# A change to a kernel

A Trainium2 kernel in raw Bass. Each change is traced through the code before it is run; then its result is given, and at the end why.

## The inputs

The reference program's inputs, by name, type and shape:

~~~text
x: float32 [3125, 32]
src: int32 [50000]
dst: int32 [50000]
edge_attr_32: float32 [50000, 32]
edge_attr_4: float32 [50000, 4]
edge_weight1: float32 [50000, 1]
L0_gnn_W1: float32 [32, 64]
L0_gnn_b1: float32 [64]
L0_gnn_W2: float32 [64, 256]
L0_gnn_b2: float32 [256]
L0_gnn_si_w0: float32 [8, 8]
L0_gnn_si_w1: float32 [8, 8]
L1_gnn_Wl: float32 [3, 32, 256]
L1_gnn_bl: float32 [3, 256]
L1_gnn_Wr: float32 [3, 32, 256]
L1_gnn_br: float32 [3, 256]
L1_gnn_att: float32 [3, 8, 32]
L1_gnn_conv_bias: float32 [3, 32]
L1_gnn_bn_gamma: float32 [3, 32]
L1_gnn_bn_beta: float32 [3, 32]
~~~

## The kernel

This version passes the check below. Parts that the changes do not touch are left out, as marked.

~~~python
import concourse.bass as bass
from concourse import mybir
from contextlib import ExitStack
F32 = mybir.dt.float32
BF16 = mybir.dt.bfloat16
I32 = mybir.dt.int32
ALU = mybir.AluOpType
ACT = mybir.ActivationFunctionType
AX = mybir.AxisListType
P = 128
N, E, C = 3125, 50000, 32
NB = 25
NP = NB * P
REAL = N - (NB - 1) * P
CH = 16
J = 25
T = CH * J
EP = T * P
CE = J * P
H, HC = 8, 256
VW = HC + 2 * H
MW = C + 2
ST = 4
NS = T // ST
ITEMS = NS + NB - 1
# ... lines 26 to 30 left out
MUL, MLP = 8, 64
ALPHA = 0.25
C110 = 3.0 ** -0.5
SI = 8.0 ** -0.5
GATHER = 16
class Chain:
    def __init__(self, eng, sem):
        self.eng, self.sem, self.n, self.base = eng, sem, 0, None
    def value(self):
        return self.n if self.base is None else self.base + self.n
    def mark(self, ins):
        ins.then_inc(self.sem, 1)
        self.n += 1
        return self.value()
    def link(self, ins):
        self.mark(ins)
        self.eng.wait_ge(self.sem, self.value())
    def enter(self, i, start, per):
        self.out, self.per = self.n, per
# ... lines 50 to 53 left out
def build(nc, A, out):
    ctx = ExitStack()
    with ctx, nc.allow_non_contiguous_dma(reason="small vectors and list transposes"):
        def sb(name, shape, dt=F32):
            return ctx.enter_context(nc.sbuf_tensor(name, shape, dt))
# ... lines 59 to 62 left out
        ea32_pad = dram("ea32_pad", (EP, C))
        ea4_pad = dram("ea4_pad", (EP, 4))
        edge_rows = dram("edge_rows", (EP, EROW))
        table = dram("table", (NP, C))
        first_rows = dram("first_rows", (EP + NP, C))
# ... lines 68 to 72 left out
        ident = sb("ident", [P, P])
        ones = sb("ones", [P, P])
        iota_f = sb("iota_f", [P, P])
# ... lines 76 to 80 left out
        srcf, dstf = src_all[:, 0:T], dst_all[:, 0:T]
# ... lines 82 to 85 left out
        walk_t = sb("walk_t", [1, P], I32)
        walk_b = sb("walk_b", [1, P], I32)
        base128 = sb("base128", [P, P])
        xres = sb("xres", [P, NB, C])
        feat = sb("feat", [P, NB, C])
# ... lines 91 to 93 left out
        xsr = sb("xsr", [P, T, MW])
        pm = sb("pm", [P, T, 2 * H])
        ring = sb("ring", [P, 2, CH, 2 * C])
        gate = sb("gate", [P, 2])
        stage = sb("stage", [P, 2, 2 * CH], I32)
        work = sb("work", [P, 14000])
        logit = work[:, 8192:8192 + CE]
        SLOTS = 4
        slotV = work[:, 0:SLOTS * ST * VW].rearrange("p (s t w) -> p s t w", s=SLOTS, t=ST)
        slotO = work[:, SLOTS * ST * VW:SLOTS * ST * (VW + P)].rearrange("p (s t w) -> p s t w", s=SLOTS, t=ST)
        acc = work[:, 6400:6400 + NB * VW].rearrange("p (b w) -> p b w", b=NB)
        conv = work[:, 13200:13200 + NB * C].rearrange("p (b c) -> p b c", c=C)
        featT = work[0:C + 1, 0:NP]
        apart = sb("apart", [P, ITEMS, ST])
# ... lines 108 to 111 left out
        wz = sb("wz", [C + 1, HC])
        attb = sb("attb", [P, HC])
        attc = sb("attc", [P, 2])
        attp = sb("attp", [P, 2, P])
# ... lines 116 to 122 stand in the diff
        ea4 = sb("ea4", [P, T, 4])
        unsorted = sb("unsorted", [1, 1], I32)
        ps = ctx.enter_context(nc.psum_tensor("ps", [P, 8, 512], F32))
        psf = ps[:, :, :].rearrange("p a b -> p (a b)")
        XT = work[:, 0:2048].rearrange("p (s q e) -> p s q e", s=2, e=P)
# ... lines 128 to 140 stand in the diff
        class Phase:
            def __enter__(self):
# ... lines 143 to 145 left out
            def sem(self, name):
                self.sems.append(nc.alloc_semaphore(name=f"{name}_{names[0]}"))
                return self.sems[-1]
            def block(self):
                return self.ctx.enter_context(nc.Block())
            def __exit__(self, *a):
                self.ctx.close()
                nc.clear_and_free_semaphores(self.sems)
# ... lines 154 to 159 stand in the diff
            padi = small[0:1, 0:1024].bitcast(I32)
            minus, beyond = stage[0:1, 0, 0:1], stage[0:1, 0, 1:2]
# ... lines 162 to 175 left out
            def _(e):
# ... lines 177 to 183 left out
                v.memset(src_all[:, T:], 0.0)
                v.memset(dst_all[:, T:], 0.0)
                v.memset(xsr[:, :, :], 0.0)
                v.memset(ring[:, :, :, :], 0.0)
                v.memset(gate[:, :], 0.0).then_inc(s_pads, 1)
                v.memset(SAME[:, :, :, :], 0.0)
                ch.link(v.memset(xres[:, :, :], 0.0))
                v.memset(siw[:, :], 0.0).then_inc(s_pads, 1)
            @block.sync
            def _(e):
                e.wait_ge(s_pads, 5)
                e.wait_ge(s_c, 1)
                n = 0
                pads = EP - E
                e.dma_start(dst_pad[EP + 1:EP + 2].rearrange("(a n) -> a n", a=1), beyond).then_inc(s_dma, 16)
                e.dma_start(dst_pad[0:1].rearrange("(a n) -> a n", a=1), minus).then_inc(s_dma, 16)
                e.dma_start(dst_pad[1:E + 1], A["dst"]).then_inc(s_dma, 16)
                e.dma_start(src_pad[0:E], A["src"]).then_inc(s_dma, 16)
                n = 4
                for o in range(0, pads, 1024):
                    w = min(1024, pads - o)
                    e.dma_start(dst_pad[1 + E + o:1 + E + o + w].rearrange("(a n) -> a n", a=1), padi[:, 0:w]).then_inc(s_dma, 16)
# ... lines 206 to 237 stand in the diff
            here, after = (work[:, k * T:(k + 1) * T].bitcast(I32) for k in range(2))
            @block.sync
            def _(e):
                for k, a in enumerate((here, after)):
                    e.dma_start(a, dst_pad[1 + k:1 + k + EP].rearrange("(p n) -> p n", n=T)).then_inc(s_in, 16)
# ... lines 243 to 252 left out
            def _(e):
                e.wait_ge(s_c, 2)
                nc.tensor.matmul(ps[:, 0, 0:1], ones[:, :], small[:, 0:1], start=True, stop=True).then_inc(s_m, 1)
        with Phase() as ph:
# ... lines 257 to 282 left out
            def _(e):
                v = nc.vector
                flag = e.value_load(unsorted[0:1, 0:1], min_val=0, max_val=1)
                with e.If(flag > 0):
# ... lines 287 to 296 left out
                    with e.Fori(0, CH) as c:
# ... lines 298 to 306 left out
                        with e.Fori(0, T) as t:
# ... lines 308 to 310 left out
                            e.wait_ge(s_cmp, c * (2 * T) + 2 * t + 2)
# ... lines 312 to 316 left out
                    with e.Fori(1, T) as t:
                        e.wait_ge(s_gate, t)
                        e.wait_ge(s_row, 64 * t + 64)
                        v.tensor_copy(rank_i, rank[:, bass.ds(t, 1)]).then_inc(s_idx, 1)
            @block.sync
# ... lines 322 to 327 stand in the diff
                    with e.Fori(0, CH) as c:
                        e.wait_ge(s_th, c * 9 + 7)
                        e.dma_start(key_i, chunks[bass.ds(c, 1), :].rearrange("a n -> (a n)").partition_broadcast(P)).then_inc(s_k, 16)
                    tiles = dst_pad[1:EP + 1].rearrange("(t p a) -> t p a", p=P, a=1)
# ... lines 332 to 334 left out
                    def load_row(t):
                        for lo, hi, a in ((0, 1, tiles), (1, 2, srcs), (2, 6, attr4), (6, 6 + C, attr32)):
                            to = row[:, lo:hi].bitcast(I32) if hi <= 2 else row[:, lo:hi]
                            at = bass.ds(t, 1) if not isinstance(t, int) else slice(t, t + 1)
# ... lines 339 to 346 left out
                    for o in range(0, EP, CE):
                        e.dma_start(dst_pad[1 + o:1 + o + CE].rearrange("(n a) -> n a", a=1), rows_i[o:o + CE, 0:1]).then_inc(s_back, 16)
                        e.dma_start(src_pad[o:o + CE].rearrange("(n a) -> n a", a=1), rows_i[o:o + CE, 1:2]).then_inc(s_back, 16)
                        e.dma_start(ea4_pad[o:o + CE, :], edge_rows[o:o + CE, 2:6]).then_inc(s_back, 16)
                        e.dma_start(ea32_pad[o:o + CE, :], edge_rows[o:o + CE, 6:6 + C]).then_inc(s_back, 16)
                        n += 4
                    e.wait_ge(s_back, 16 * n)
        TR = T // 4
# ... lines 355 to 361 stand in the diff
            rowsf = [logit[0:TR, (3 + k) * 512:(4 + k) * 512] for k in range(3)] + [work[0:TR, 7112:7624]]
            before = small[:, 404:404 + T]
# ... lines 364 to 370 left out
            def _(e):
# ... lines 372 to 380 stand in the diff
                e.wait_ge(s_w, 33)
                e.dma_start(pm[0:1, 0:8, :].rearrange("p a b -> p (a b)"), walk_d[0:1, :]).then_inc(s_w, 16)
                e.dma_start(pm[0:1, 8:16, :].rearrange("p a b -> p (a b)"), walk_d[1:2, :]).then_inc(s_w, 16)
                e.dma_start(base128[:, :], row_bcast(walk_d[1, :])).then_inc(s_w, 16)
# ... lines 385 to 390 stand in the diff
            def _(e):
                e.iota(place_i, pattern=[[P, T]], base=0, channel_multiplier=1).then_inc(s_e, 1)
            @block.scalar
            def _(e):
                e.wait_ge(s_same, 1)
                e.dma_start(same_d, same[0:P:H, :]).then_inc(s_same_out, 16)
            @block.vector
            def _(e):
# ... lines 399 to 403 left out
                v.memset(small[:, 1000:1001], 0.0).then_inc(s_conv, 1)
                ch.link(v.tensor_scalar(lastd, lastd, 7, None, ALU.arith_shift_right))
                ch.link(v.tensor_copy(key, lastd))
                ch.link(v.tensor_tensor(key, key, iota_f[:, 0:NS], ALU.add))
                ch.link(v.tensor_scalar(cmpk, key, part_f[:, 0:1], None, ALU.is_lt))
# ... lines 409 to 415 stand in the diff
                ch.link(v.tensor_tensor(work[:, 0:CE], repf[:, 1:CE + 1], repf[:, 0:CE], ALU.not_equal))
# ... lines 417 to 421 left out
                v.memset(small[:, 1001:1002], 0.0).then_inc(s_w, 1)
                e.wait_ge(s_t, 4)
# ... lines 424 to 438 left out
            def _(e):
                e.wait_ge(s_conv, 1)
                for k in range(4):
                    for b in range(4):
                        last = nc.tensor.transpose(psf[:, k * 512 + b * TR:k * 512 + (b + 1) * TR],
                                                   rowsf[k][:, b * P:(b + 1) * P], ident[0:TR, 0:TR])
                    last.then_inc(s_t, 1)
        def layer_norm_relu(src, dst):
            with Phase() as ph:
                s_c, s_q = ph.sem("dve_step"), ph.sem("root")
# ... lines 449 to 467 left out
                def _(e):
                    e.wait_ge(s_c, 6)
                    nc.scalar.activation(var, var, ACT.Sqrt).then_inc(s_q, 1)
        def turn_features():
            with Phase() as ph:
                s_t = ph.sem("turned")
                s_e = ph.sem("copied")
# ... lines 475 to 477 left out
                def _(e):
                    nc.vector.memset(featT[C:C + 1, :], 1.0)
                @block.tensor
                def _(e):
                    for g, w in groups:
                        for b in range(w):
                            last = nc.tensor.transpose(ps[0:C, g // 4, b * P:(b + 1) * P], feat[:, g + b, :], ident[:, :])
                        last.then_inc(s_t, 1)
                @block.scalar
                def _(e):
                    for g, w in groups:
                        e.wait_ge(s_t, g // 4 + 1)
                        nc.scalar.activation(featT[0:C, g * P:(g + w) * P], ps[0:C, g // 4, 0:w * P], ACT.Copy).then_inc(s_e, 1)
        def write_table():
            with Phase() as ph:
                s_o = ph.sem("table_out")
                block = ph.block()
                @block.sync
                def _(e):
                    e.dma_start(table.rearrange("(b p) c -> p b c", p=P), feat[:, :, :]).then_inc(s_o, 16)
                    e.wait_ge(s_o, 16)
# ... lines 499 to 504 left out
        def gather_program(e, s_ready, s_gath, s_gate, s_dst=None):
# ... lines 506 to 510 left out
            def window(par, need):
# ... lines 512 to 522 left out
        def pairs(e, body, chains=()):
# ... lines 524 to 533 left out
        def first(x):
            return isinstance(x, int)
        def wait(e, sem, x):
            if not (isinstance(x, int) and x <= 0):
                e.wait_ge(sem, x)
        layer_norm_relu(xres, feat)
        with Phase() as ph:
            s_c = ph.sem("dve_step")
            block = ph.block()
# ... lines 543 to 549 stand in the diff
        GW = CH * GATHER
        with Phase() as ph:
            s_ready = [ph.sem("staged0"), ph.sem("staged1")]
# ... lines 553 to 560 stand in the diff
                gather_program(e, s_ready, s_gath, s_gate)
            @block.sync
            def _(e):
                ea_v = ea32_pad.rearrange("(c j p) k -> j p c k", c=CH, p=P)
                def window(j, par, i):
                    wait(e, s_t, 4 * j - 4 if not first(j) or j >= 2 else 0)
                    e.dma_start(EA[:, par, :, :], ea32_rows(j)).then_inc(s_ea[par], 16)
# ... lines 568 to 571 left out
                pairs(e, window)
            @block.tensor
            def _(e):
                def turn(j, par, i, g):
# ... lines 576 to 596 stand in the diff
                        if g < 2:
                            turn(j, par, i, g + 2)
                        elif not last:
# ... lines 600 to 610 left out
            def _(e):
                def window(j, par, i):
# ... lines 613 to 623 stand in the diff
                v = nc.vector
# ... lines 625 to 705 stand in the diff
                        e.wait_ge(s_acc, k + 1)
                        row = acc[:, bass.ds(b, 1), 0:width].rearrange("p a w -> p (a w)")
                        v.tensor_tensor(row, row, ps[:, slot, 0:width], ALU.add).then_inc(s_acc, 1)
                    def round_of(k, before):
                        t4 = walk(walk_t, k, 4, T - ST)
# ... lines 711 to 718 left out
                    for u, b in enumerate(walk(walk_b, ITEMS - 2, 2, NB - 1)):
                        add(ITEMS - 2 + u, 2 + u, b)
                @block.scalar
                def _(e):
# ... lines 723 to 733 stand in the diff
                        for u in range(4):
                            select(4 * i + u, u)
                @block.tensor
# ... lines 737 to 743 stand in the diff
                                                    start=(t == 0), stop=(t == ST - 1))
                        last.then_inc(s_mm, 1)
                    for k in range(4):
                        item(k, k)
                    with e.Fori(1, ITEMS // 4) as i:
                        for u in range(4):
# ... lines 750 to 756 stand in the diff
            s_w = ph.sem("scaled")
# ... lines 758 to 760 left out
            def _(e):
                e.iota(small[:, 64:64 + NB].bitcast(I32), pattern=[[P, NB]], base=EP, channel_multiplier=1).then_inc(s_i, 1)
# ... lines 763 to 780 left out
            def _(e):
                e.wait_ge(s_w, 1)
                for b in range(NB):
                    last = nc.tensor.matmul(psf[:, b * C:(b + 1) * C], featT[0:C, b * P:(b + 1) * P], siw[:, :], start=True, stop=True)
                last.then_inc(s_m, 1)
        layer_norm_relu(xres, feat)
        for l in range(L):
# ... lines 788 to 791 left out
            with Phase() as ph:
                s_in, s_c = ph.sem("weights_in"), ph.sem("dve_step")
# ... lines 794 to 833 left out
                def _(e):
                    e.dma_start(table.rearrange("(b p) c -> p b c", p=P), feat[:, :, :]).then_inc(s_f, 16)
                    e.wait_ge(s_f, 16)
                @block.gpsimd
                def _(e):
                    for b in range(NB):
                        e.indirect_dma_start(out=first_rows[:, :], out_offset=bass.IndirectOffsetOnAxis(ap=first_at[:, b:b + 1], axis=0),
                                             in_=feat[:, b, :], in_offset=None).then_inc(s_sc, 16)
                    e.wait_ge(s_sc, 16 * NB)
                @block.tensor
                def _(e):
                    for b in range(NB):
                        wait(e, s_r, b - 1)
                        nc.tensor.matmul(ps[:, b % 2, 0:HC], featT[:, b * P:(b + 1) * P], wz[:, :], start=True, stop=True).then_inc(s_z, 1)
                @block.scalar
                def _(e):
                    for b in range(NB):
                        e.wait_ge(s_z, b + 1)
                        wait(e, s_l, b - 1)
                        nc.scalar.activation(rz[:, b % 2, :], ps[:, b % 2, 0:HC], ACT.Copy).then_inc(s_r, 1)
# ... lines 854 to 870 left out
            with Phase() as ph:
# ... lines 872 to 879 left out
                def _(e):
                    gather_program(e, s_ready, s_gath, s_gate, s_dst)
# ... lines 882 to 966 left out
                def _(e):
# ... lines 968 to 970 left out
                    def window(j, par, i):
# ... lines 972 to 979 left out
                        if not (first(j) and j + 2 >= J):
                            e.wait_ge(s_gate, j + 1)
                            e.wait_ge(s_xs, 4 * j + 4)
                            at = bass.ds(j, 1) if not first(j) else slice(j, j + 1)
# ... lines 984 to 989 left out
            with Phase() as ph:
                s_c, s_d, s_e, s_t, s_o = (ph.sem(n) for n in ("dve_step", "carries", "exp", "turned", "copied"))
# ... lines 992 to 1034 left out
                def _(e):
                    e.wait_ge(s_c, 11)
                    nc.scalar.activation(logit[:, :], logit[:, :], ACT.Exp).then_inc(s_e, 1)
                @block.tensor
                def _(e):
                    e.wait_ge(s_e, 1)
                    for j in range(J):
                        wait(e, s_o, j - 1)
                        nc.tensor.transpose(ps[:, j % 2, 0:P], logit[:, j * P:(j + 1) * P], ident[:, :])
                        nc.tensor.transpose(ps[:, j % 2, P:2 * P], SCAN_F[:, j * P:(j + 1) * P], ident[:, :]).then_inc(s_t, 1)
            def attention_values(v, slot, t4):
                v.tensor_copy(slotV[:, slot, :, HC:], pm[:, bass.ds(t4, ST), :])
                return v.tensor_tensor(slotV[:, slot, :, 0:HC].rearrange("p t (h c) -> p t h c", c=C),
                                pm[:, bass.ds(t4, ST), 0:H, None].to_broadcast([P, ST, H, C]),
                                xsr[:, bass.ds(t4, ST), None, 0:C].to_broadcast([P, ST, H, C]), ALU.mult)
# ... lines 1050 to 1062 stand in the diff
                    ch = Chain(e, s_c)
                    ch.link(v.tensor_scalar(cb, count[:, :], -1.0, BIG, ALU.add, ALU.mult))
                    ch.link(v.tensor_tensor(m1, acc[:, :, HC + H:], cb[:, :, None].to_broadcast([P, NB, H]), ALU.add))
                    ch.link(v.tensor_tensor(mx, m1, lself[:, :, :], ALU.max))
                    ch.link(v.tensor_tensor(m1, m1, mx, ALU.subtract))
                    ch.link(v.tensor_tensor(m2, lself[:, :, :], mx, ALU.subtract))
                    e.wait_ge(s_x, 1)
                    ch.link(v.tensor_tensor(mx, acc[:, :, HC:HC + H], m1, ALU.mult))
# ... lines 1071 to 1120 stand in the diff
                flat = work[:, 0:NB * C].rearrange("p (b c) -> p b c", c=C)
                part = small[:, 0:C]
# ... lines 1123 to 1151 left out
                def _(e):
                    e.wait_ge(s_c, base)
                    nc.tensor.matmul(ps[:, 0, 0:C], ones[:, :], part, start=True, stop=True).then_inc(s_m, 1)
                    e.wait_ge(s_c, base + 5)
                    nc.tensor.matmul(ps[:, 1, 0:C], ones[:, :], part, start=True, stop=True).then_inc(s_m, 1)
                @block.scalar
                def _(e):
                    e.wait_ge(s_c, base + 6)
                    nc.scalar.activation(rstd, var, ACT.Sqrt).then_inc(s_q, 1)
        with Phase() as ph:
            s_o = ph.sem("out_written")
            block = ph.block()
            @block.sync
            def _(e):
                e.dma_start(out[0:(NB - 1) * P, :].rearrange("(b p) c -> p b c", p=P), xres[:, 0:NB - 1, :]).then_inc(s_o, 16)
                e.dma_start(out[(NB - 1) * P:N, :], xres[0:REAL, NB - 1, :]).then_inc(s_o, 16)
                e.wait_ge(s_o, 32)
# ... lines 1169 to 1184 left out
~~~

## The check

Each version is built for the chip and then run in the instruction-level simulator with its race detector on. The run must end, and the outputs must be finite and agree with the reference within bounds. A version can fail by a data race, a semaphore race, a deadlock, NaN or inf, wrong values, a read of memory that it has not written, or a refusal by the build. The simulator fills memory that was never written with NaN and refuses most reads of bytes that still belong to an earlier tile.

## Change 1, to the kernel above

~~~diff
--- before.py
+++ after.py
@@ -116,7 +116,7 @@
         bz = sb("bz", [P, 4])
         wlr = sb("wlr", [P, 2, C])
         vecs = sb("vecs", [P, 4, HC])
-        w1_sb = sb("w1_sb", [C, MLP])
+        w1_sb = sb("w1_sb", [P, MLP])
         b1_sb = sb("b1_sb", [MLP, 1])
         w2_sb = sb("w2_sb", [MLP + 1, HC])
         siw = sb("siw", [C, C])
@@ -128,13 +128,13 @@
         RE = work[:, 2048:6144].rearrange("p (s h e) -> p s h e", s=4, h=2)
         SAME = work[:, 6144:7168].bitcast(BF16).rearrange("p (s q e) -> p s q e", s=2, e=P)
         EA = work[:, 0:1024].rearrange("p (s c k) -> p s c k", s=2, k=C)
-        EAT = work[0:C, 1024:2048].rearrange("p (s e) -> p s e", s=2)
+        EAT = work[:, 1024:1024 + 2 * P].rearrange("p (s e) -> p s e", s=2)
         H1T = work[0:MLP + 1, 2048:3072].rearrange("p (s e) -> p s e", s=2)
-        COEF = work[:, 3072:3840].rearrange("p (c r i) -> p c r i", c=CH, r=6)
-        PROD = work[:, 3840:5376].rearrange("p (s t r) -> p s t r", s=2, t=2)
-        RED = work[:, 5376:6144].rearrange("p (c r o) -> p c r o", c=CH, r=6)
-        TMP = work[:, 6144:6528].rearrange("p (c i m) -> p c i m", c=CH, m=3)
-        XC = work[:, 6528:7040].rearrange("p (c r) -> p c r", r=C)
+        COEF = work[:, 3072:4608].rearrange("p (s c r i) -> p s c r i", s=2, c=CH, r=6)
+        RED = work[:, 4608:5376].rearrange("p (c r o) -> p c r o", c=CH, r=6)
+        TMP = work[:, 5376:5760].rearrange("p (c i m) -> p c i m", c=CH, m=3)
+        XC = work[:, 5760:6784].rearrange("p (s c r) -> p s c r", s=2, r=C)
+        PROD = work[:, 6784:9856].rearrange("p (s t r) -> p s t r", s=2, t=4)
         SCAN_F = work[:, 0:CE]
         SCAN_B = work[:, CE:2 * CE]
         names = [0]
@@ -154,6 +154,7 @@
                 nc.all_engine_barrier()
         def row_bcast(ap, parts=P):
             return ap.partition_broadcast(parts)
+        s_attr = nc.alloc_semaphore(name="attributes_copied")
         with Phase() as ph:
             s_x, s_pads, s_pool, s_dma, s_c = (ph.sem(n) for n in ("x_in", "pads_set", "pool_step", "pad_copies", "dve_step"))
             block = ph.block()
@@ -206,32 +207,34 @@
                     w = min(1024, EP - E - o)
                     e.dma_start(src_pad[E + o:E + o + w].rearrange("(a n) -> a n", a=1), padi[:, 0:w]).then_inc(s_dma, 16)
                     n += 2
-                e.dma_start(ea32_pad[0:E, :], A["edge_attr_32"]).then_inc(s_dma, 16)
-                e.dma_start(ea4_pad[0:E, :], A["edge_attr_4"]).then_inc(s_dma, 16)
                 e.dma_start(xres[:, 0:NB - 1, :], A["x"][0:(NB - 1) * P, :].rearrange("(b p) c -> p b c", p=P)).then_inc(s_dma, 16)
                 e.dma_start(xres[0:REAL, NB - 1, :], A["x"][(NB - 1) * P:N, :]).then_inc(s_dma, 16)
-                e.dma_start(w1_sb[:, :], A["L0_gnn_W1"]).then_inc(s_dma, 16)
+                for k in range(4):
+                    e.dma_start(w1_sb[k * C:(k + 1) * C, :], A["L0_gnn_W1"]).then_inc(s_dma, 16)
                 e.dma_start(b1_sb[:, :], A["L0_gnn_b1"].rearrange("(p a) -> p a", a=1)).then_inc(s_dma, 16)
-                e.dma_start(w2_sb[0:MLP, :], A["L0_gnn_W2"]).then_inc(s_dma, 16)
-                e.dma_start(w2_sb[MLP:MLP + 1, :], A["L0_gnn_b2"].rearrange("(a n) -> a n", a=1)).then_inc(s_dma, 16)
+                W2, b2 = A["L0_gnn_W2"], A["L0_gnn_b2"].rearrange("(a n) -> a n", a=1)
+                for at, lo, hi in ((0, 0, 64), (64, 192, 256), (128, 64, 192)):
+                    e.dma_start(w2_sb[0:MLP, at:at + hi - lo], W2[:, lo:hi]).then_inc(s_dma, 16)
+                    e.dma_start(w2_sb[MLP:MLP + 1, at:at + hi - lo], b2[:, lo:hi]).then_inc(s_dma, 16)
                 e.dma_start(siw[0:MUL, 0:MUL], A["L0_gnn_si_w0"]).then_inc(s_dma, 16)
-                n += 9
+                n += 2 + 4 + 1 + 6 + 1
                 for m in range(3):
                     e.dma_start(siw[MUL + m:C:3, MUL + m:C:3], A["L0_gnn_si_w1"]).then_inc(s_dma, 16)
                     n += 1
                 e.wait_ge(s_dma, 16 * n)
             @block.scalar
             def _(e):
+                e.dma_start(ea32_pad[0:E, :], A["edge_attr_32"]).then_inc(s_attr, 16)
+                e.dma_start(ea4_pad[0:E, :], A["edge_attr_4"]).then_inc(s_attr, 16)
                 e.wait_ge(s_pads, 3)
-                k = 0
                 for o in range(E, EP, P):
                     w = min(P, EP - o)
                     e.dma_start(ea32_pad[o:o + w, :], work[0:w, 0:C]).then_inc(s_x, 16)
                     e.dma_start(ea4_pad[o:o + w, :], work[0:w, 0:4]).then_inc(s_x, 16)
-                    k += 2
                 e.wait_ge(s_pads, 4)
-                e.dma_start(first_rows[0:EP, :].rearrange("(t p) c -> p t c", p=P), xsr[:, :, 0:C]).then_inc(s_x, 16)
-                e.wait_ge(s_x, 16 * k + 16)
+                e.dma_start(first_rows[0:EP, :].rearrange("(p t) c -> p (t c)", p=P),
+                            xsr[:, :, :].rearrange("p t k -> p (t k)")[:, 0:T * C]).then_inc(s_x, 16)
+                e.wait_ge(s_x, 16 * 2 * -(-(EP - E) // P) + 16)
         with Phase() as ph:
             s_in, s_c, s_m = ph.sem("lists_in"), ph.sem("dve_step"), ph.sem("counted")
             block = ph.block()
@@ -322,6 +325,7 @@
             def _(e):
                 flag = e.value_load(unsorted[0:1, 0:1], min_val=0, max_val=1)
                 with e.If(flag > 0):
+                    e.wait_ge(s_attr, 32)
                     e.dma_start(dcol.bitcast(I32), dst_pad[1:EP + 1].rearrange("(t p) -> p t", p=P)).then_inc(s_st, 16)
                     e.wait_ge(s_st, 16)
                     chunks = dst_pad[1:EP + 1].rearrange("(c n) -> c n", n=CE)
@@ -355,7 +359,7 @@
         slotless = work[:, 7624:8024]
         with Phase() as ph:
             s_in, s_t, s_c, s_w, s_rep = (ph.sem(n) for n in ("lists_in", "lists_turned", "dve_step", "walk_out", "dst_in"))
-            s_conv, s_same, s_same_out, s_e = (ph.sem(n) for n in ("lists_float", "same_set", "same_out", "places"))
+            s_conv, s_same, s_same_out, s_e, s_ea4 = (ph.sem(n) for n in ("lists_float", "same_set", "same_out", "places", "attr4_in"))
             same = xsr[:, 0:CE // MW + 1, :].rearrange("p a b -> p (a b)")[:, 0:CE // 2].bitcast(BF16)
             block = ph.block()
             rows = [logit[0:TR, k * 512:(k + 1) * 512] for k in range(3)] + [work[0:TR, 6600:7112]]
@@ -372,9 +376,10 @@
                 for k, a in enumerate((src_pad[0:EP], dst_pad[1:EP + 1], dst_pad[2:EP + 2], dst_pad[0:EP])):
                     e.dma_start(rows[k].bitcast(I32), a.rearrange("(p n) -> p n", n=512)).then_inc(s_in, 16)
                 e.dma_start(lastd, row_bcast(dst_pad[1:EP + 1].rearrange("(s n) -> s n", n=ST * P)[:, ST * P - 1]),).then_inc(s_in, 16)
-                e.dma_start(ea4[:, :, :], ea4_pad.rearrange("(t p) k -> p t k", p=P)).then_inc(s_rep, 16)
                 for c in range(CH):
                     e.dma_start(rep[c * H:(c + 1) * H, :], row_bcast(dst_pad[c * CE:(c + 1) * CE + 2], H)).then_inc(s_rep, 16)
+                e.wait_ge(s_attr, 32)
+                e.dma_start(ea4[:, :, :], ea4_pad.rearrange("(t p) k -> p t k", p=P)).then_inc(s_ea4, 16)
                 e.wait_ge(s_w, 1)
                 e.dma_start(walk_d.rearrange("a p -> p a"), tk[:, 0:2]).then_inc(s_w, 16)
                 e.dma_start(pens_d, small[:, 400:402]).then_inc(s_w, 16)
@@ -385,6 +390,7 @@
                 for k in range(2):
                     e.dma_start(pens[:, k, :], pens_d[:, k].rearrange("(c h) -> h c", h=H)).then_inc(s_w, 16)
                 e.wait_ge(s_w, 33 + 80)
+                e.wait_ge(s_ea4, 16)
             place_i = pm[:, 100:100 + T // (2 * H), :].rearrange("p a b -> p (a b)").bitcast(I32)
             place = pm[:, 200:200 + T // (2 * H), :].rearrange("p a b -> p (a b)")
             @block.gpsimd
@@ -409,7 +415,7 @@
                 ch.link(v.tensor_reduce(tk[:, 2:3], cmpk, AX.X, ALU.add))
                 ch.link(v.tensor_scalar(tk[:, 0:1], tk[:, 2:3], float(ST), None, ALU.mult))
                 ch.link(v.tensor_tensor(tk[:, 1:2], part_f[:, 0:1], tk[:, 2:3], ALU.subtract))
-                e.wait_ge(s_rep, 16 * CH + 16)
+                e.wait_ge(s_rep, 16 * CH)
                 ch.link(v.tensor_copy(repf, rep))
                 ch.link(v.tensor_tensor(same[:, :], repf[:, 1:CE + 1], repf[:, 0:CE], ALU.is_equal))
                 v.memset(small[:, 1003:1004], 0.0).then_inc(s_same, 1)
@@ -543,7 +549,9 @@
             @block.vector
             def _(e):
                 ch = Chain(e, s_c)
-                ch.link(nc.vector.memset(work[:, 2048:3072], 1.0))
+                ch.mark(nc.vector.memset(H1T[:, :, :], 1.0))
+                ch.link(nc.vector.tensor_scalar(w2_sb[:, :], w2_sb[:, :], ALPHA, None, ALU.mult))
+                ch.link(nc.vector.tensor_scalar(w2_sb[:, 64:128], w2_sb[:, 64:128], C110, None, ALU.mult))
                 for par in range(2):
                     nc.vector.tensor_copy(stage[:, par, 0:CH], src_jc[:, par, :])
         write_table()
@@ -553,8 +561,9 @@
             s_gath = [ph.sem("gathered0"), ph.sem("gathered1")]
             s_gate = ph.sem("gate_passed")
             s_ea = [ph.sem("attr0"), ph.sem("attr1")]
-            s_t, s_tc, s_h, s_hr, s_w, s_pr, s_c, s_red = (
-                ph.sem(n) for n in ("attr_turned", "attr_copied", "hidden", "hidden_relu", "weights", "products", "dve_step", "reduced"))
+            s_t, s_tc, s_h, s_hr, s_w, s_pr, s_c, s_red, s_xc, s_cf = (ph.sem(n) for n in (
+                "attr_turned", "attr_copied", "hidden", "hidden_relu", "weights", "products", "dve_step", "reduced",
+                "rows_copied", "coefficients"))
             block = ph.block()
             @block.gpsimd
             def _(e):
@@ -576,21 +585,22 @@
                     if g == 0:
                         e.wait_ge(s_ea[par], 16 * i + 16)
                     wait(e, s_tc, 4 * j + g - 1)
-                    for k in range(4):
-                        last = nc.tensor.transpose(ps[0:C, g % 2, k * P:(k + 1) * P], EA[:, par, 4 * g + k, :], ident[:, :])
-                    last.then_inc(s_t, 1)
+                    nc.tensor.transpose(ps[:, g % 2, 0:P], EA[:, par, 4 * g:4 * g + 4, :].rearrange("p c k -> p (c k)"),
+                                        ident[:, :]).then_inc(s_t, 1)
                 def hidden(j, g):
                     e.wait_ge(s_tc, 4 * j + g + 1)
                     wait(e, s_hr, 4 * j + g - 1)
-                    nc.tensor.matmul(ps[0:MLP, 2 + g % 2, :], w1_sb[:, :], EAT[:, g % 2, :], start=True, stop=True).then_inc(s_h, 1)
+                    for k in range(4):
+                        last = nc.tensor.matmul(ps[0:MLP, 2 + g % 2, k * P:(k + 1) * P], w1_sb[k * C:(k + 1) * C, :],
+                                                EAT[k * C:(k + 1) * C, g % 2, :], start=True, stop=True)
+                    last.then_inc(s_h, 1)
                 def weights(j, g):
                     e.wait_ge(s_hr, 4 * j + g + 1)
-                    wait(e, s_pr, 8 * j + 2 * g - 2)
+                    wait(e, s_pr, 4 * j + g - 1)
                     for k in range(4):
                         last = nc.tensor.matmul(ps[:, 4 + 2 * (g % 2) + k // 2, (k % 2) * HC:(k % 2 + 1) * HC],
                                                 H1T[:, g % 2, k * P:(k + 1) * P], w2_sb[:, :], start=True, stop=True)
-                        if k % 2:
-                            last.then_inc(s_w, 1)
+                    last.then_inc(s_w, 1)
                 def window(j, par, i):
                     for g in range(4):
                         last = first(j) and j == J - 1
@@ -613,11 +623,19 @@
                     for g in range(4):
                         e.wait_ge(s_t, 4 * j + g + 1)
                         wait(e, s_h, 4 * j + g - 1)
-                        nc.scalar.activation(EAT[:, g % 2, :], ps[0:C, g % 2, :], ACT.Copy).then_inc(s_tc, 1)
+                        nc.scalar.activation(EAT[:, g % 2, :], ps[:, g % 2, 0:P], ACT.Copy).then_inc(s_tc, 1)
                         e.wait_ge(s_h, 4 * j + g + 1)
-                        wait(e, s_w, 8 * j + 2 * g - 2)
+                        wait(e, s_w, 4 * j + g - 1)
                         nc.scalar.activation(H1T[0:MLP, g % 2, :], ps[0:MLP, 2 + g % 2, :], ACT.Relu,
                                              bias=b1_sb[:, :]).then_inc(s_hr, 1)
+                        if g == 1:
+                            e.wait_ge(s_gath[par], GW * i + GW)
+                            wait(e, s_cf, j - 1)
+                            wait(e, s_pr, 4 * j - 4)
+                            for q in range(4):
+                                nc.scalar.activation(XC[:, par, 4 * q:4 * q + 4, :], ring[:, par, q:CH:4, 0:C], ACT.Copy).then_inc(s_xc, 1)
+                            e.wait_ge(s_xc, 5 * j + 4)
+                            nc.scalar.activation(COEF[:, par, :, 2, :], XC[:, par, :, 0:MUL], ACT.Copy).then_inc(s_xc, 1)
                 pairs(e, window)
             @block.vector
             def _(e):
@@ -625,81 +643,71 @@
                 ch = Chain(e, s_c)
                 v.memset(small[:, 0:1], 0.0).then_inc(s_ready[0], 1)
                 v.memset(small[:, 1:2], 0.0).then_inc(s_ready[1], 1)
-                per = 2 * (14 + 8 * 3)
                 def window(j, par, i):
                     at = bass.ds(j, 1) if not first(j) else slice(j, j + 1)
                     sh = ea4[:, :, :].rearrange("p (c j) k -> p j c k", j=J)[:, at, :, :].rearrange("p a c k -> p (a c) k")
-                    e.wait_ge(s_gath[par], GW * i + GW)
-                    for g in range(4):
-                        ch.mark(v.tensor_copy(XC[:, 4 * g:4 * g + 4, :], ring[:, par, g:CH:4, 0:C]))
-                    e.wait_ge(s_c, ch.value())
-                    x = XC
-                    xv = x[:, :, MUL:C].rearrange("p c (i m) -> p c i m", m=3)
-                    sh0 = sh[:, :, 0:1]
-                    ch.link(v.tensor_scalar(COEF[:, :, 1, :], x[:, :, 0:MUL], ALPHA, None, ALU.mult))
-                    ch.mark(v.tensor_tensor(COEF[:, :, 0, :], COEF[:, :, 1, :], sh0.to_broadcast([P, CH, MUL]), ALU.mult))
-                    for m in range(3):
-                        ch.mark(v.tensor_tensor(TMP[:, :, :, m], xv[:, :, :, m], sh[:, :, 1 + m:2 + m].to_broadcast([P, CH, MUL]), ALU.mult))
-                    for m in range(3):
-                        ch.link(v.tensor_tensor(COEF[:, :, 2 + m, :], xv[:, :, :, m], sh0.to_broadcast([P, CH, MUL]), ALU.mult))
-                    ch.link(v.tensor_reduce(COEF[:, :, 5, :], TMP[:, :, :, :], AX.X, ALU.add))
-                    ch.mark(v.tensor_scalar(COEF[:, :, 2:5, :], COEF[:, :, 2:5, :], ALPHA, None, ALU.mult))
-                    ch.link(v.tensor_scalar(COEF[:, :, 5, :], COEF[:, :, 5, :], ALPHA * C110, None, ALU.mult))
+                    sh1 = sh[:, :, None, 1:4].to_broadcast([P, CH, MUL, 3])
+                    cf = COEF[:, par, :, :, :]
+                    e.wait_ge(s_xc, 5 * j + 5)
+                    xv = XC[:, par, :, MUL:C].rearrange("p c (i m) -> p c i m", m=3)
+                    ch.mark(v.tensor_tensor(cf[:, :, 0, :], XC[:, par, :, 0:MUL], sh[:, :, 0:1].to_broadcast([P, CH, MUL]), ALU.mult))
+                    ch.link(v.tensor_tensor(cf[:, :, 3:6, :], xv.rearrange("p c i m -> p c m i"),
+                                            sh[:, :, 0:1, None].to_broadcast([P, CH, 3, MUL]), ALU.mult))
+                    ch.link(v.tensor_tensor(TMP[:, :, :, :], xv, sh1, ALU.mult))
+                    ch.link(v.tensor_reduce(cf[:, :, 1, :], TMP[:, :, :, :], AX.X, ALU.add))
                     if not (first(j) and j + 2 >= J):
                         e.wait_ge(s_gate, j + 1)
                         v.tensor_copy(stage[:, par, 0:CH], src_next[:, at, :].rearrange("p a c -> p (a c)")).then_inc(s_ready[par], 1)
-                    for u in range(8):
-                        e.wait_ge(s_w, 8 * j + u + 1)
-                        W = ps[:, 4 + u % 4, :].rearrange("p (t r) -> p t r", t=2)
-                        pr = PROD[:, u % 2, :, :]
-                        cf = COEF[:, 2 * u:2 * u + 2, :, :].rearrange("p t r i -> p t (r i)")
-                        v.tensor_tensor(pr[:, :, 0:128].rearrange("p t (k o) -> p t k o", o=MUL),
-                                        W[:, :, 0:128].rearrange("p t (k o) -> p t k o", o=MUL),
-                                        cf[:, :, 0:16, None].to_broadcast([P, 2, 16, MUL]), ALU.mult)
+                    for g in range(4):
+                        e.wait_ge(s_w, 4 * j + g + 1)
+                        W = ps[:, 4 + 2 * (g % 2):6 + 2 * (g % 2), :].rearrange("p a (t r) -> p (a t) r", t=2)
+                        pr = PROD[:, g % 2, :, :]
+                        c4 = cf[:, 4 * g:4 * g + 4, :, :].rearrange("p t r i -> p t (r i)")
+                        first_three = v.tensor_tensor(pr[:, :, 0:192].rearrange("p t (k o) -> p t k o", o=MUL),
+                                                      W[:, :, 0:192].rearrange("p t (k o) -> p t k o", o=MUL),
+                                                      c4[:, :, 0:24, None].to_broadcast([P, 4, 24, MUL]), ALU.mult)
+                        if g == 0:
+                            first_three.then_inc(s_cf, 1)
                         for m in range(3):
-                            v.tensor_tensor(pr[:, :, 128 + 64 * m:192 + 64 * m].rearrange("p t (k o) -> p t k o", o=MUL),
-                                            W[:, :, 128:192].rearrange("p t (k o) -> p t k o", o=MUL),
-                                            cf[:, :, 16 + 8 * m:24 + 8 * m, None].to_broadcast([P, 2, MUL, MUL]), ALU.mult)
-                        last = v.tensor_tensor(pr[:, :, 320:384].rearrange("p t (k o) -> p t k o", o=MUL),
-                                               W[:, :, 192:256].rearrange("p t (k o) -> p t k o", o=MUL),
-                                               cf[:, :, 40:48, None].to_broadcast([P, 2, MUL, MUL]), ALU.mult)
+                            last = v.tensor_tensor(pr[:, :, 192 + 64 * m:256 + 64 * m].rearrange("p t (k o) -> p t k o", o=MUL),
+                                                   W[:, :, 192:256].rearrange("p t (k o) -> p t k o", o=MUL),
+                                                   c4[:, :, 24 + 8 * m:32 + 8 * m, None].to_broadcast([P, 4, MUL, MUL]), ALU.mult)
                         last.then_inc(s_pr, 1)
-                        e.wait_ge(s_pr, 8 * j + u + 1)
-                        v.tensor_reduce(RED[:, 2 * u:2 * u + 2, :, :].rearrange("p t r o -> p (t r) o"),
+                        e.wait_ge(s_pr, 4 * j + g + 1)
+                        v.tensor_reduce(RED[:, 4 * g:4 * g + 4, :, :].rearrange("p t r o -> p (t r) o"),
                                         pr.rearrange("p t (r i o) -> p (t r) o i", i=MUL, o=MUL), AX.X, ALU.add).then_inc(s_red, 1)
-                    e.wait_ge(s_red, 8 * j + 8)
+                    e.wait_ge(s_red, 4 * j + 4)
                     msg = xsr[:, :, :].rearrange("p (c j) k -> p j c k", j=J)[:, at, :, :].rearrange("p a c k -> p (a c) k")
-                    ch.mark(v.tensor_tensor(msg[:, :, 0:MUL], RED[:, :, 0, :], RED[:, :, 5, :], ALU.add))
-                    mv = msg[:, :, MUL:C].rearrange("p c (o m) -> p c o m", m=3)
-                    for m in range(3):
-                        ch.link(v.tensor_tensor(TMP[:, :, :, m], RED[:, :, 1, :], sh[:, :, 1 + m:2 + m].to_broadcast([P, CH, MUL]), ALU.mult))
-                    for m in range(3):
-                        ch.link(v.tensor_tensor(mv[:, :, :, m], TMP[:, :, :, m], RED[:, :, 2 + m, :], ALU.add))
-                pairs(e, window, [(ch, 2 * 22)])
+                    ch.mark(v.tensor_tensor(msg[:, :, 0:MUL], RED[:, :, 0, :], RED[:, :, 1, :], ALU.add))
+                    ch.link(v.tensor_tensor(TMP[:, :, :, :], RED[:, :, 2, :, None].to_broadcast([P, CH, MUL, 3]), sh1, ALU.mult))
+                    ch.mark(v.tensor_tensor(msg[:, :, MUL:C].rearrange("p c (o m) -> p c o m", m=3), TMP[:, :, :, :],
+                                            RED[:, :, 3:6, :].rearrange("p c m o -> p c o m"), ALU.add))
+                pairs(e, window, [(ch, 2 * 7)])
         def walk(table, k, n, most):
             at = slice(k, k + n) if first(k) else bass.ds(k, n)
             return list(nc.values_load_multi_w_load_instructions(
                 table[0:1, at], engines=(mybir.EngineType.DVE,), min_val=0, max_val=most,
                 skip_runtime_bounds_check_because="the walk is made on the chip and ends at the last tile and block")[1])
-        with Phase() as ph:
-            block = ph.block()
-            @block.vector
-            def _(e):
-                with e.Fori(0, ITEMS // 4) as i:
-                    for u, t4 in enumerate(walk(walk_t, 4 * i, 4, T - ST)):
-                        k = bass.ds(4 * i + u, 1)
-                        nc.vector.tensor_tensor(apart[:, k, :].rearrange("p a t -> p (a t)"), base128[:, k].to_broadcast([P, ST]),
-                                                dstf[:, bass.ds(t4, ST)], ALU.subtract)
-        def segment_sums(width, edge_values):
+        def segment_sums(width, edge_values, on_dve=0):
             with Phase() as ph:
-                s_v, s_o, s_mm, s_acc = (ph.sem(n) for n in ("values", "selected", "sums", "added"))
+                s_v, s_o, s_mm, s_acc, s_ap = (ph.sem(n) for n in ("values", "selected", "sums", "added", "apart"))
                 block = ph.block()
+                on_act = ST - on_dve
                 @block.vector
                 def _(e):
                     v = nc.vector
                     v.memset(acc[:, :, :], 0.0).then_inc(s_acc, 1)
                     def make(k, slot, t4):
+                        if on_dve:
+                            item = slice(k, k + 1) if first(k) else bass.ds(k, 1)
+                            v.tensor_tensor(apart[:, item, :].rearrange("p a t -> p (a t)"), base128[:, item].to_broadcast([P, ST]),
+                                            dstf[:, bass.ds(t4, ST)], ALU.subtract).then_inc(s_ap, 1)
                         wait(e, s_mm, k - SLOTS + 1)
+                        if on_dve:
+                            e.wait_ge(s_ap, k + 1)
+                            for t in range(on_act, ST):
+                                v.tensor_scalar(slotO[:, slot, t, :], iota_f[:, :], apart[:, item, t:t + 1].rearrange("p a t -> p (a t)"),
+                                                0.0, ALU.add, ALU.is_equal)
                         edge_values(v, slot, t4).then_inc(s_v, 1)
                     def add(k, slot, b):
                         e.wait_ge(s_mm, k + 1)
@@ -723,11 +731,13 @@
                     def select(k, slot):
                         wait(e, s_mm, k - SLOTS + 1)
                         item = slice(k, k + 1) if first(k) else bass.ds(k, 1)
-                        for t in range(ST):
+                        if on_dve:
+                            e.wait_ge(s_ap, k + 1)
+                        for t in range(on_act):
                             nc.scalar.activation(slotO[:, slot, t, :], iota_f[:, :], ACT.Abs,
                                                  bias=apart[:, item, t:t + 1].rearrange("p a t -> p (a t)")).then_inc(s_o, 1)
-                        e.wait_ge(s_o, k * (ST + 1) + ST)
-                        nc.scalar.activation(slotO[:, slot, :, :], slotO[:, slot, :, :], ACT.Relu, scale=-1.0, bias=1.0).then_inc(s_o, 1)
+                        e.wait_ge(s_o, k * (on_act + 1) + on_act)
+                        nc.scalar.activation(slotO[:, slot, 0:on_act, :], slotO[:, slot, 0:on_act, :], ACT.Relu, scale=-1.0, bias=1.0).then_inc(s_o, 1)
                     for k in range(4):
                         select(k, k)
                     with e.Fori(1, ITEMS // 4) as i:
@@ -737,7 +747,7 @@
                 def _(e):
                     def item(k, slot):
                         e.wait_ge(s_v, k + 1)
-                        e.wait_ge(s_o, (k + 1) * (ST + 1))
+                        e.wait_ge(s_o, (k + 1) * (on_act + 1))
                         wait(e, s_acc, k - SLOTS + 2 if not (first(k) and k < SLOTS) else 0)
                         for t in range(ST):
                             last = nc.tensor.matmul(ps[:, slot, 0:width], slotO[:, slot, t, :], slotV[:, slot, t, 0:width],
@@ -750,7 +760,7 @@
                             item(4 * i + u, u)
         def message_values(v, slot, t4):
             return v.tensor_copy(slotV[:, slot, :, 0:MW], xsr[:, bass.ds(t4, ST), :])
-        segment_sums(MW, message_values)
+        segment_sums(MW, message_values, on_dve=2)
         turn_features()
         with Phase() as ph:
             s_m, s_c = ph.sem("self"), ph.sem("dve_step")
@@ -1050,13 +1060,17 @@
             segment_sums(VW, attention_values)
             with Phase() as ph:
                 s_c, s_x = ph.sem("dve_step"), ph.sem("exps")
+                s_g, s_t, s_a, s_m, s_o = (ph.sem(n) for n in ("means", "turned", "turned_copied", "heads", "conv"))
                 block = ph.block()
+                G = 5
                 NH = NB * H
                 m1 = small[:, 0:NH].rearrange("p (b h) -> p b h", h=H)
                 m2 = small[:, NH:2 * NH].rearrange("p (b h) -> p b h", h=H)
                 w12 = small[:, 0:2 * NH]
                 mx = small[:, 2 * NH:3 * NH].rearrange("p (b h) -> p b h", h=H)
                 cb = small[:, 3 * NH:3 * NH + NB]
+                own = work[:, 0:G * HC].rearrange("p (b h c) -> p b h c", h=H, c=C)
+                AT = work[:, G * HC:3 * G * HC].rearrange("p (s b k n) -> p s b k n", s=2, b=G, k=2)
                 @block.vector
                 def _(e):
                     v = nc.vector
@@ -1071,50 +1085,54 @@
                     ch.link(v.tensor_tensor(mx, mx, m2, ALU.add))
                     ch.link(v.tensor_scalar(mx, mx, 1e-16, None, ALU.add))
                     ch.link(v.reciprocal(mx, mx))
-                    ch.link(v.tensor_tensor(m1, m1, mx, ALU.mult))
+                    ch.mark(v.tensor_tensor(m1, m1, mx, ALU.mult))
                     ch.link(v.tensor_tensor(m2, m2, mx, ALU.mult))
-                    for g in range(0, NB, 5):
-                        a = acc[:, g:g + 5, 0:HC].rearrange("p b (h c) -> p b h c", c=C)
-                        t = work[:, 0:5 * HC].rearrange("p (b h c) -> p b h c", h=H, c=C)
-                        ch.mark(v.tensor_tensor(a, a, m1[:, g:g + 5, :, None].to_broadcast([P, 5, H, C]), ALU.mult))
-                        ch.link(v.tensor_tensor(t, feat[:, g:g + 5, None, :].to_broadcast([P, 5, H, C]),
-                                                m2[:, g:g + 5, :, None].to_broadcast([P, 5, H, C]), ALU.mult))
-                        ch.link(v.tensor_tensor(a, a, t, ALU.add))
-                @block.scalar
-                def _(e):
-                    e.wait_ge(s_c, 5)
-                    nc.scalar.activation(w12, w12, ACT.Exp).then_inc(s_x, 1)
-            with Phase() as ph:
-                s_t, s_a, s_m, s_o = (ph.sem(n) for n in ("turned", "turned_copied", "heads", "conv"))
-                block = ph.block()
-                G = 5
-                AT = work[:, 0:2 * G * P].rearrange("p (b k n) -> p b k n", b=G, k=2)
+                    def conv_out(g):
+                        e.wait_ge(s_m, g + 1)
+                        v.tensor_tensor(conv[:, g * G:(g + 1) * G, :], ps[:, 6 + g % 2, 0:G * C].rearrange("p (b c) -> p b c", c=C),
+                                        vecs[:, 1, None, 0:C].to_broadcast([P, G, C]), ALU.add).then_inc(s_o, 1)
+                    for g in range(NB // G):
+                        lo, hi = g * G, (g + 1) * G
+                        a = acc[:, lo:hi, 0:HC].rearrange("p b (h c) -> p b h c", c=C)
+                        ch.mark(v.tensor_tensor(a, a, m1[:, lo:hi, :, None].to_broadcast([P, G, H, C]), ALU.mult))
+                        ch.link(v.tensor_tensor(own, feat[:, lo:hi, None, :].to_broadcast([P, G, H, C]),
+                                                m2[:, lo:hi, :, None].to_broadcast([P, G, H, C]), ALU.mult))
+                        v.tensor_tensor(a, a, own, ALU.add).then_inc(s_g, 1)
+                        e.wait_ge(s_g, g + 1)
+                        if g >= 2:
+                            conv_out(g - 2)
+                    conv_out(NB // G - 2)
+                    conv_out(NB // G - 1)
                 @block.tensor
                 def _(e):
-                    for g in range(NB // G):
-                        wait(e, s_a, g)
-                        for b in range(G):
-                            for k in range(2):
-                                last = nc.tensor.transpose(psf[:, (2 * b + k) * P:(2 * b + k + 1) * P], acc[:, g * G + b, k * P:(k + 1) * P], ident[:, :])
-                        last.then_inc(s_t, 1)
+                    def heads(g):
                         e.wait_ge(s_a, g + 1)
                         wait(e, s_o, g - 1)
                         for b in range(G):
                             for k in range(2):
-                                last = nc.tensor.matmul(ps[:, 4 + g % 2, b * C:(b + 1) * C], AT[:, b, k, :], wlr[:, k, :], start=(k == 0), stop=(k == 1))
+                                last = nc.tensor.matmul(ps[:, 6 + g % 2, b * C:(b + 1) * C], AT[:, g % 2, b, k, :], wlr[:, k, :],
+                                                        start=(k == 0), stop=(k == 1))
                         last.then_inc(s_m, 1)
+                    for g in range(NB // G):
+                        e.wait_ge(s_g, g + 1)
+                        wait(e, s_a, g - 1)
+                        for b in range(G):
+                            for k in range(2):
+                                n = (g % 2) * 3 * 512 + (2 * b + k) * P
+                                last = nc.tensor.transpose(psf[:, n:n + P], acc[:, g * G + b, k * P:(k + 1) * P], ident[:, :])
+                        last.then_inc(s_t, 1)
+                        if g:
+                            heads(g - 1)
+                    heads(NB // G - 1)
                 @block.scalar
                 def _(e):
+                    e.wait_ge(s_c, 5)
+                    nc.scalar.activation(w12, w12, ACT.Exp).then_inc(s_x, 1)
                     for g in range(NB // G):
                         e.wait_ge(s_t, g + 1)
-                        wait(e, s_m, g)
-                        nc.scalar.activation(AT[:, :, :, :].rearrange("p b k n -> p (b k n)"), psf[:, 0:2 * G * P], ACT.Copy).then_inc(s_a, 1)
-                @block.vector
-                def _(e):
-                    for g in range(NB // G):
-                        e.wait_ge(s_m, g + 1)
-                        nc.vector.tensor_tensor(conv[:, g * G:(g + 1) * G, :], ps[:, 4 + g % 2, 0:G * C].rearrange("p (b c) -> p b c", c=C),
-                                                vecs[:, 1, None, 0:C].to_broadcast([P, G, C]), ALU.add).then_inc(s_o, 1)
+                        wait(e, s_m, g - 1)
+                        nc.scalar.activation(AT[:, g % 2, :, :, :].rearrange("p b k n -> p (b k n)"),
+                                             psf[:, (g % 2) * 3 * 512:(g % 2) * 3 * 512 + 2 * G * P], ACT.Copy).then_inc(s_a, 1)
             with Phase() as ph:
                 s_c, s_m, s_q = (ph.sem(n) for n in ("dve_step", "node_sums", "root"))
                 block = ph.block()
~~~

### Trace

1. The hunks, in order.
- `w1_sb` grows to [128, 64].
- `EAT` becomes [128, 2, 128]; `COEF`, `XC` gain a parity axis; `PROD` is 6784:9856 of `work`.
- New global semaphore `s_attr`.
- Setup: `W1` loaded four times, `w2_sb` columns permuted, `n` recounted, attribute copies moved to ScalarE's queue on `s_attr`.
- Sort branch and `ea4` load wait on `s_attr`; new `s_ea4`; `s_rep` count drops by 16.
- `w2_sb` scaled by `ALPHA`, `C110`.
- Message phase, TensorE: one transpose per group, four K=32 matmuls into bank `2 + g % 2`, `s_w` and `s_pr` counted per group.
- ScalarE takes the `XC` copies and `COEF` row 2 (`s_xc`, `s_cf`).
- VectorE window rewritten; chain length 7.
- `segment_sums`: `apart` made inside, `on_dve=2`, `s_ap`.
- Two attention phases merged; banks 0-2, 3-5, 6-7.

2. Layout and counts. `work` ranges: `EAT` 1024:1280, `H1T` 2048:3072, `COEF` 1536 = 2·16·6·8, `RED` 768, `TMP` 384, `XC` 1024, `PROD` 3072 = 2·4·384, ending at 9856 < 14000. They are disjoint. Setup DMAs: 2 + 4 + 1 + 6 + 1 = 14, equal to `n += 2 + 4 + 1 + 6 + 1`. `EP - E` = 1200, ten trips, 20 DMAs; `16 * 2 * -(-1200 // 128)` evaluates as `(32 * -(...))` = 320, plus 16, as before. `xsr` is all zero there, so the new order into `first_rows` is harmless.

3. `s_attr`. Both copies increment by 16; each waiter asks for 32, the full count. `ea4` is read by VectorE in a later phase, after `e.wait_ge(s_ea4, 16)`. `ea32_pad` is read by the sync queue, which has passed `e.wait_ge(s_attr, 32)`. `s_rep` now has 16 DMAs, matching `16 * CH`. Closed.

4. The `hidden` matmuls. The transpose writes `ps[:, g % 2, 0:P]` with partition = (chunk k, channel); ScalarE copies it to `EAT`. The loop, for j = 0, g = 0:
- k = 0: operands on partitions 0:32, output `ps[0:64, 2, 0:128]`
- k = 1: partitions 32:64, output `ps[0:64, 2, 128:256]`
- k = 2: partitions 64:96, output `ps[0:64, 2, 256:384]`
- k = 3: partitions 96:128, output `ps[0:64, 2, 384:512]`

Is the start partition legal? The Trainium skill, "TensorE: Matmul & The Clock Gate", gives tile positions at 0/32/64/96, with the row taken from where `lhsT` and `rhs` start. Both operands start at `k * C`, so the operands are legal. The same page states that K=32 matmuls sliced this way land in distinct row groups and run concurrently, starting a few ns apart.

Are the four writes ordered? All go to bank `2 + g % 2`, quadrants 0 and 1. Only the last carries an increment, `last.then_inc(s_h, 1)`, and no wait stands between them. The Trainium skill, "PSUM — Partial Sum Buffer", states that different row tiles may not access the same bank at the same time and that software must synchronise them; two writes from different row tiles of one tiling mode into one bank and quadrant raise the collision error at four or more columns. It adds that disjoint columns do not help. Here each writes 128 columns. Start and end in program order do not keep the writes from overlapping. The old code had a single matmul from row tile 0. This is a PSUM bank conflict, met on the first group of the first window on every schedule.

5. `s_cf` and `s_xc`, briefly. ScalarE at window j, g = 1 waits `s_cf >= j - 1` and `s_pr >= 4j - 4`. For j = 2: `s_cf >= 1`, `s_pr >= 4`, so VectorE has finished all products of window 0, the last readers of `COEF` parity 0, and its reads of `XC` parity 0, which stand before them. `s_xc`: 5 per window; `5j + 4` precedes the read of `XC`, VectorE waits `5j + 5`. A cycle? ScalarE at j = 2 needs only window 0 of VectorE; VectorE window 0 needs `s_w` up to 4, which needs `s_hr` of window 0. None. `s_gath[par]` needs the gather of window j, staged by VectorE in window j − 2, before that window's products. `gather_program` and the gate are left out, so ring reuse rests on `s_ready` following `s_xc >= 5j + 5`, which it does in VectorE's order.

6. Weight banks. Group g uses banks 4-5 or 6-7; `wait(e, s_pr, 4 * j + g - 1)` at g = 2, j = 0 asks 1, the end of group 0's reads. All four matmuls have K = 65 from partition 0, one row tile. `H1T` reuse: `s_w >= 4j + g - 1`. Closed by those two waits.

7. VectorE neighbours. Chain count: mark, link, link, link, mark, link, mark = 7, matching `2 * 7`. The final `ch.mark` reads `TMP` and `RED` with no wait; the next window writes `TMP` only after a `ch.link` whose value includes that mark. `PROD[g % 2]`: the reduce of g = 0 reads it, products of g = 2 rewrite it, with only `s_pr` of g = 1 between; the old code had the same distance, and the later `s_pr` increment comes from an instruction behind that reduce in VectorE's in-order queue. It is a write after a read, a lesser doubt than step 4.

8. Values. New columns: 0:64 old 0:64, 64:128 old 192:256 (scaled `ALPHA·C110`), 128:192 old 64:128, 192:256 old 128:192. Rows: 0 x·sh0, 1 dot, 2 x, 3:6 xv·sh0. Output `RED0 + RED1`, and `RED2·sh1 + RED3:6`. This equals the old sum.

9. `segment_sums`. With `on_dve=2`, `s_o` rises 3 per item: waits `3k + 2` and `3(k + 1)`. `apart[k]` is read after `s_ap >= k + 1` on both engines. VectorE's `slotO` rows 2, 3 precede the `s_v` increment. `is_equal(iota + apart, 0)` equals `relu(1 − |·|)` on integers. The calls of `make` are partly left out; later calls reuse `apart` from this pass.

10. Merged phase. `own` 0:1280, `AT` 1280:3840, below `acc` at 6400. The marks counted by `s_c >= 5` are unchanged. Transposes of g = 2 wait `s_a >= 1`, freeing banks 0-2. `heads(g)` waits `s_o >= g - 1`; `conv_out(g - 2)` runs after `s_g >= g + 1` and needs `heads(g - 2)`, issued in trip g − 1. No cycle. `e.wait_ge(s_g, g + 1)` guards `own`.

11. Weighing. Counts, layouts and values hold in steps 2, 3, 5, 6 and 8 to 10. The certain fault is step 4: four row-tile matmuls write one bank with no wait between them. A build refusal of the partition-96 operands would come earlier, but the tile position rule allows it. The forecast is a PSUM bank conflict in the first `hidden` call.

Verdict before the run: it fails with a data race (chance of passing: 22 in 100).

### Result

The version failed with a data race.

~~~text
PsumBankConflict: PSUM bank conflict (core 0): PE WRITE(ps) and the earlier PE WRITE(ps) both use PSUM bank 2, partitions 0-31, and nothing orders them: the earlier instruction is PE instruction #20 and engine PE is only synchronized with PE instructions through #18. PSUM collision: two Tensor Engine matmuls from different row tiles (stationary operands at SBUF partitions 0 and 32, tiling mode 32x64) write the same PSUM bank quadrant (partitions 0-63 and 0-63) without ordering. The PE array runs different row tiles of one tiling mode concurrently; on trn2 this is NRT error 1004 (PSUM_COLLISION) at 4 or more fp32 columns per matmul and silently wrong sums at 1-2 columns.
Prior Instruction I-1136 :  PE Matmult wait:S[attr_copied_8]>=1 out=[dt.float32@ps_set+1024:[[4096, 64], [1, 128]]] in=[dt.float32@work_set+1024:[[14000, 32], [1, 128]], dt.float32@w1_sb_set:[[64, 32], [1, 64]]] start_tensor_calc=True stop_tensor_calc=True tile_size=(32, 64) tile_position=(0, 0) 
Current Instruction I-1137 :  PE Matmult out=[dt.float32@ps_set+1152:[[4096, 64], [1, 128]]] in=[dt.float32@work_set+449024:[[14000, 32], [1, 128]], dt.float32@w1_sb_set+2048:[[64, 32], [1, 64]]] start_tensor_calc=True stop_tensor_calc=True tile_size=(32, 64) tile_position=(32, 0) 
~~~

## Trying a fix

Step 4 found it: I-1136 and I-1137 are k = 0 and k = 1 of `hidden`, row tiles 0 and 32, both in bank 2. A repair must order each quarter's completion before the next; no four banks are free. The other printed matmuls keep to one row tile.

~~~diff
--- before.py
+++ after.py
@@ -565,4 +565,5 @@
                 "attr_turned", "attr_copied", "hidden", "hidden_relu", "weights", "products", "dve_step", "reduced",
                 "rows_copied", "coefficients"))
+            s_hk = ph.sem("hidden_quarter")
             block = ph.block()
             @block.gpsimd
@@ -594,4 +595,7 @@
                         last = nc.tensor.matmul(ps[0:MLP, 2 + g % 2, k * P:(k + 1) * P], w1_sb[k * C:(k + 1) * C, :],
                                                 EAT[k * C:(k + 1) * C, g % 2, :], start=True, stop=True)
+                        if k < 3:
+                            last.then_inc(s_hk, 1)
+                            e.wait_ge(s_hk, 12 * j + 3 * g + k + 1)
                     last.then_inc(s_h, 1)
                 def weights(j, g):
~~~

Each of the first three quarters now signals on completion and TensorE waits before issuing the next. Three signals per group give 12 per window, so the wait value is exact, and every later increment follows the wait. The fourth still raises `s_h` once, leaving other counts intact. The wait needs only an already issued matmul, so it adds no cycle. The remaining risk is a fault hidden behind this one, in the rewritten window, `segment_sums` or the merged phase. Chance of passing: 82 in 100.

The patched version passed the check.

The run confirms that ordering the four quarters clears the conflict; the patched version was not run on a chip. The patch cures the fault: each of the first three quarters completes before the next is issued. It gives up their overlap but keeps the single transpose. "A repair must order each quarter's completion" is too strong: weights zero-padded to 128 partitions would leave one row tile. The printed code shows no other place to mend.

## Why change 1 failed

The Trainium skill, "PSUM — Partial Sum Buffer", decides the case: different row tiles of one tiling mode may not write one bank × quadrant at once, and software must order them. Before the change `hidden` issued one matmul per bank, from one row tile, so queue order was enough. The chip would be harmed too: error 1004 at four or more fp32 columns, here 128 (not run).

The trace in hindsight. Step 4 decided it, by the real cause and on the first `hidden` call. One clause of step 5 is false: ScalarE at j = 2 needs more than window 0 of VectorE, since `wait(e, s_w, 4 * j + g - 1)` asks 8 at g = 1, and the weights of window 1, group 3 wait for `s_pr >= 6`, which VectorE reaches only in window 1. Its conclusion that there is no cycle stands, as the patched version keeps the same waits and ran to its end. The result settles that the build accepts the partition-96 operands, the doubt of step 11, since the run reached the simulator. The `PROD` reuse doubted in step 7 stands unchanged in the patched version, so the checker accepts it; on the chip it is not run. Steps 5 (`gather_program`, the gate) and 9 (the calls of `make`) rested on left-out lines and said so. Step 3 took the reader of `ea32_pad` from `ea32_rows`, whose definition is left out.

To carry over. When one matmul is split into several whose operands start at different 32-partition offsets, list the PSUM bank and quadrants each writes: writes of different row tiles into one bank × quadrant with no wait between them can collide, even on disjoint columns.
